# Expert-phase gather ring resized, and the row-start table for expert tiles recomputed

A Trainium2 kernel in raw Bass, reviewed for correctness before it was run.

## The reference

~~~python
import numpy as np
import jax
import jax.numpy as jnp
def _softmax(x, axis=-1):
    return jax.nn.softmax(x, axis=axis)
def _gelu(x):
    return jax.nn.gelu(x, approximate=True)
def _silu(x):
    return jax.nn.silu(x)
def _sigmoid(x):
    return jax.nn.sigmoid(x)
def _layernorm(x, axis=-1, eps=1e-05):
    m = jnp.mean(x, axis=axis, keepdims=True)
    v = jnp.var(x, axis=axis, keepdims=True)
    return (x - m) / jnp.sqrt(v + eps)
def _scatter_add(tgt, idx, src, axis=0):
    return tgt.at[idx].add(src)
def _segment_sum(src, seg, n):
    return jax.ops.segment_sum(src, seg, n)
kernel_name = 'mk_decoder_preln_d1_seqx_r8_be996e'
def setup_inputs(seed: int=0):
    np.random.seed(seed)
    _w = jnp.asarray
    def _rec_inputs():
        import jax
        import jax.numpy as jnp
        _rk = jax.random.key(seed)
        x = -0.0003929 + 0.9999 * jax.random.normal(jax.random.fold_in(_rk, 1), (32, 64, 256), jnp.float32)
        _lenS = 64 - jax.random.randint(jax.random.fold_in(_rk, 7), (32,), 0, max(1, 64 // 4) + 1, jnp.int32)
        _lenS2 = 64 - jax.random.randint(jax.random.fold_in(_rk, 8), (32,), 0, max(1, 64 // 4) + 1, jnp.int32)
        _ctx_2048P = jax.random.normal(jax.random.fold_in(_rk, 11), (32, 16, 256), jnp.float32)
        _ctx_2048c = jax.random.dirichlet(jax.random.fold_in(_rk, 511), 0.3 * jnp.ones((16,), jnp.float32), (32, 64))
        _ctx_2048t = jnp.einsum('bsk,bkd->bsd', _ctx_2048c, _ctx_2048P)
        _ctx_2048t = _ctx_2048t * jax.lax.rsqrt(jnp.mean(jnp.square(_ctx_2048t)) + 1e-12) * 0.953939
        ctx_2048 = 2.81802e-05 + 1.00001 * (_ctx_2048t + 0.3 * jax.random.normal(jax.random.fold_in(_rk, 611), (32, 64, 256), jnp.float32))
        return (x, ctx_2048)
    x, ctx_2048 = _rec_inputs()
    def _L0_attn_setup():
        import jax, jax.numpy as jnp
        import numpy as np
        EMBED_DIM = 256
        NUM_HEADS = 16
        HEAD_DIM = EMBED_DIM // NUM_HEADS
        GROUP = 32
        NEG = -1000000000.0
        def _s2_attn(x, Wq, bq, Wk, bk, Wv, bv):
            B, N, C = x.shape
            H, hd, gs = (NUM_HEADS, HEAD_DIM, GROUP)
            G = N // gs
            half = H // 2
            def heads(t):
                return t.reshape(B, N, H, hd).transpose(0, 2, 1, 3)
            q = heads(x @ Wq.T + bq)
            k = heads(x @ Wk.T + bk)
            v = heads(x @ Wv.T + bv)
            def shift(t, s):
                return jnp.concatenate([t[:, :half], jnp.roll(t[:, half:], s, axis=2)], axis=1)
            q, k, v = (shift(q, -(gs // 2)), shift(k, -(gs // 2)), shift(v, -(gs // 2)))
            qg = q.reshape(B, H, G, gs, hd)
            kg = k.reshape(B, H, G, gs, hd)
            vg = v.reshape(B, H, G, gs, hd)
            scores = jnp.einsum('bhgqd,bhgkd->bhgqk', qg, kg) / np.sqrt(hd).astype(x.dtype)
            causal = jnp.triu(jnp.ones((gs, gs), bool), 1)
            scores = jnp.where(causal, NEG, scores)
            attn = jax.nn.softmax(scores, axis=-1)
            out = jnp.einsum('bhgqk,bhgkd->bhgqd', attn, vg).reshape(B, H, N, hd)
            out = shift(out, gs // 2)
            return out.transpose(0, 2, 1, 3).reshape(B, N, C)
        key = jax.random.key(seed)
        ks = jax.random.split(key, 4)
        B, N, C = (2, 1024, EMBED_DIM)
        s = 1.0 / np.sqrt(C).astype(np.float32)
        return {'x': jax.random.normal(ks[0], (B, N, C), jnp.float32), 'Wq': jax.random.normal(ks[1], (C, C), jnp.float32) * s, 'bq': jnp.zeros((C,), jnp.float32), 'Wk': jax.random.normal(ks[2], (C, C), jnp.float32) * s, 'bk': jnp.zeros((C,), jnp.float32), 'Wv': jax.random.normal(ks[3], (C, C), jnp.float32) * s, 'bv': jnp.zeros((C,), jnp.float32)}
    _L0_attn_all = _L0_attn_setup()
    _L0_attn_in = {k: v for k, v in _L0_attn_all.items() if k in ('Wq', 'bq', 'Wk', 'bk', 'Wv', 'bv')}
    del _L0_attn_all
    def _L0_xattn_setup():
        import jax, jax.numpy as jnp
        import numpy as np
        NUM_HEADS = 8
        def _proj(W, x):
            return jnp.einsum('oi,bin->bon', W, x)
        def _split_heads(x, h):
            B, D, N = x.shape
            return x.reshape(B, D, h, N // h).transpose(2, 0, 1, 3)
        def _mha(XQ, XK, XV, Wq, Wk, Wv, Wo):
            B, D, N = XQ.shape
            h = NUM_HEADS
            Nh = N // h
            q = _split_heads(_proj(Wq, XQ), h)
            k = _split_heads(_proj(Wk, XK), h)
            v = _split_heads(_proj(Wv, XV), h)
            scores = jnp.einsum('hbdn,hben->hbde', q, k) / jnp.sqrt(jnp.asarray(Nh, q.dtype))
            p = jax.nn.softmax(scores, axis=-1)
            out = jnp.einsum('hbde,hben->hbdn', p, v)
            attn_heads = out.transpose(1, 2, 0, 3).reshape(B, D, N)
            return _proj(Wo, XQ - attn_heads)
        key = jax.random.key(seed)
        ks = jax.random.split(key, 7)
        B, D, N = (16, 64, 256)
        sc = 1.0 / np.sqrt(D)
        return {'X_Query': jax.random.normal(ks[0], (B, D, N), jnp.float32), 'X_Key': jax.random.normal(ks[1], (B, D, N), jnp.float32), 'X_Value': jax.random.normal(ks[2], (B, D, N), jnp.float32), 'W_q': jax.random.normal(ks[3], (D, D), jnp.float32) * sc, 'W_k': jax.random.normal(ks[4], (D, D), jnp.float32) * sc, 'W_v': jax.random.normal(ks[5], (D, D), jnp.float32) * sc, 'W_o': jax.random.normal(ks[6], (D, D), jnp.float32) * sc}
    _L0_xattn_all = _L0_xattn_setup()
    _L0_xattn_in = {k: v for k, v in _L0_xattn_all.items() if k in ('W_q', 'W_k', 'W_v', 'W_o')}
    del _L0_xattn_all
    def _L0_ffn_setup():
        import jax, jax.numpy as jnp
        import numpy as np
        NUM_EXPERTS = 8
        TOP_K = 2
        EMB = 256
        MLP = 512
        B, S = (4, 128)
        key = jax.random.key(seed)
        ks = jax.random.split(key, 5)
        scale_x = 1.0
        return {'x': jax.random.normal(ks[0], (B, S, EMB), dtype=jnp.float32), 'gate_kernel': jax.random.normal(ks[1], (EMB, NUM_EXPERTS), dtype=jnp.float32) / np.sqrt(EMB), 'w0_kernel': jax.random.normal(ks[2], (NUM_EXPERTS, EMB, MLP), dtype=jnp.float32) / np.sqrt(EMB), 'w1_kernel': jax.random.normal(ks[3], (NUM_EXPERTS, EMB, MLP), dtype=jnp.float32) / np.sqrt(EMB), 'wo_kernel': jax.random.normal(ks[4], (NUM_EXPERTS, MLP, EMB), dtype=jnp.float32) / np.sqrt(MLP)}
    _L0_ffn_all = _L0_ffn_setup()
    _L0_ffn_in = {k: v for k, v in _L0_ffn_all.items() if k in ('gate_kernel', 'w0_kernel', 'w1_kernel', 'wo_kernel')}
    del _L0_ffn_all
    return {'x': x, 'ctx_2048': ctx_2048, 'L0_attn_Wq': _L0_attn_in['Wq'], 'L0_attn_bq': _L0_attn_in['bq'], 'L0_attn_Wk': _L0_attn_in['Wk'], 'L0_attn_bk': _L0_attn_in['bk'], 'L0_attn_Wv': _L0_attn_in['Wv'], 'L0_attn_bv': _L0_attn_in['bv'], 'L0_xattn_W_q': _L0_xattn_in['W_q'], 'L0_xattn_W_k': _L0_xattn_in['W_k'], 'L0_xattn_W_v': _L0_xattn_in['W_v'], 'L0_xattn_W_o': _L0_xattn_in['W_o'], 'L0_ffn_gate_kernel': _L0_ffn_in['gate_kernel'], 'L0_ffn_w0_kernel': _L0_ffn_in['w0_kernel'], 'L0_ffn_w1_kernel': _L0_ffn_in['w1_kernel'], 'L0_ffn_wo_kernel': _L0_ffn_in['wo_kernel']}
def reference(x, ctx_2048, L0_attn_Wq, L0_attn_bq, L0_attn_Wk, L0_attn_bk, L0_attn_Wv, L0_attn_bv, L0_xattn_W_q, L0_xattn_W_k, L0_xattn_W_v, L0_xattn_W_o, L0_ffn_gate_kernel, L0_ffn_w0_kernel, L0_ffn_w1_kernel, L0_ffn_wo_kernel):
    import jax
    import jax.numpy as jnp
    def _L0_attn_ref(x, Wq, bq, Wk, bk, Wv, bv):
        import jax, jax.numpy as jnp
        import numpy as np
        EMBED_DIM = 256
        NUM_HEADS = 16
        HEAD_DIM = EMBED_DIM // NUM_HEADS
        GROUP = 32
        NEG = -1000000000.0
        def _s2_attn(x, Wq, bq, Wk, bk, Wv, bv):
            B, N, C = x.shape
            H, hd, gs = (NUM_HEADS, HEAD_DIM, GROUP)
            G = N // gs
            half = H // 2
            def heads(t):
                return t.reshape(B, N, H, hd).transpose(0, 2, 1, 3)
            q = heads(x @ Wq.T + bq)
            k = heads(x @ Wk.T + bk)
            v = heads(x @ Wv.T + bv)
            def shift(t, s):
                return jnp.concatenate([t[:, :half], jnp.roll(t[:, half:], s, axis=2)], axis=1)
            q, k, v = (shift(q, -(gs // 2)), shift(k, -(gs // 2)), shift(v, -(gs // 2)))
            qg = q.reshape(B, H, G, gs, hd)
            kg = k.reshape(B, H, G, gs, hd)
            vg = v.reshape(B, H, G, gs, hd)
            scores = jnp.einsum('bhgqd,bhgkd->bhgqk', qg, kg) / np.sqrt(hd).astype(x.dtype)
            causal = jnp.triu(jnp.ones((gs, gs), bool), 1)
            scores = jnp.where(causal, NEG, scores)
            attn = jax.nn.softmax(scores, axis=-1)
            out = jnp.einsum('bhgqk,bhgkd->bhgqd', attn, vg).reshape(B, H, N, hd)
            out = shift(out, gs // 2)
            return out.transpose(0, 2, 1, 3).reshape(B, N, C)
        return _s2_attn(x, Wq, bq, Wk, bk, Wv, bv)
    def _L0_xattn_ref(X_Query, X_Key, X_Value, W_q, W_k, W_v, W_o):
        import jax, jax.numpy as jnp
        import numpy as np
        NUM_HEADS = 8
        def _proj(W, x):
            return jnp.einsum('oi,bin->bon', W, x)
        def _split_heads(x, h):
            B, D, N = x.shape
            return x.reshape(B, D, h, N // h).transpose(2, 0, 1, 3)
        def _mha(XQ, XK, XV, Wq, Wk, Wv, Wo):
            B, D, N = XQ.shape
            h = NUM_HEADS
            Nh = N // h
            q = _split_heads(_proj(Wq, XQ), h)
            k = _split_heads(_proj(Wk, XK), h)
            v = _split_heads(_proj(Wv, XV), h)
            scores = jnp.einsum('hbdn,hben->hbde', q, k) / jnp.sqrt(jnp.asarray(Nh, q.dtype))
            p = jax.nn.softmax(scores, axis=-1)
            out = jnp.einsum('hbde,hben->hbdn', p, v)
            attn_heads = out.transpose(1, 2, 0, 3).reshape(B, D, N)
            return _proj(Wo, XQ - attn_heads)
        return _mha(X_Query, X_Key, X_Value, W_q, W_k, W_v, W_o)
    def _L0_ffn_ref(x, gate_kernel, w0_kernel, w1_kernel, wo_kernel):
        import jax, jax.numpy as jnp
        import numpy as np
        NUM_EXPERTS = 8
        TOP_K = 2
        EMB = 256
        MLP = 512
        B, S = (4, 128)
        gate_logits = jnp.einsum('bsd,de->bse', x, gate_kernel)
        top_k_weights, top_k_indices = jax.lax.top_k(gate_logits, TOP_K)
        top_k_weights = jax.nn.softmax(top_k_weights.astype(jnp.float32), axis=-1).astype(x.dtype)
        one_hot = jax.nn.one_hot(top_k_indices, NUM_EXPERTS, dtype=x.dtype)
        combine = jnp.einsum('bsk,bske->bse', top_k_weights, one_hot)
        h0 = jnp.einsum('bsd,edm->bsem', x, w0_kernel)
        h1 = jnp.einsum('bsd,edm->bsem', x, w1_kernel)
        inter = jax.nn.silu(h0) * h1
        out = jnp.einsum('bse,bsem,emd->bsd', combine, inter, wo_kernel)
        return out
    x = x + _L0_attn_ref(_layernorm(x, axis=-1), L0_attn_Wq, L0_attn_bq, L0_attn_Wk, L0_attn_bk, L0_attn_Wv, L0_attn_bv)
    x = x + _L0_xattn_ref(_layernorm(x, axis=-1), ctx_2048, ctx_2048, L0_xattn_W_q, L0_xattn_W_k, L0_xattn_W_v, L0_xattn_W_o)
    x = x + _L0_ffn_ref(_layernorm(x, axis=-1), L0_ffn_gate_kernel, L0_ffn_w0_kernel, L0_ffn_w1_kernel, L0_ffn_wo_kernel)
    return x
_drawn_inputs = setup_inputs
def setup_inputs(seed=0):
    import zlib
    import numpy as np
    out = dict(_drawn_inputs(seed))
    spreads = {'L0_attn_bq': (0.0, 0.1), 'L0_attn_bk': (0.0, 0.1), 'L0_attn_bv': (0.0, 0.1)}
    factors = {}
    for name, (base, spread) in spreads.items():
        noise = np.random.default_rng([zlib.crc32(name.encode()), seed]).standard_normal(out[name].shape)
        drawn = base * np.exp(spread * noise) if base else spread * noise
        out[name] = jnp.asarray(drawn.astype(out[name].dtype))
    for name, factor in factors.items():
        out[name] = (out[name] * factor).astype(out[name].dtype)
    return out
~~~

## The kernel before

This version failed with a data race:

~~~text
RaceCondition: Single-core race (core 0)
WRITE(VA2F) without proper synchronization with prior op READ(VA2F) which is PE instruction #2700, but this WRITE is only synchronized with PE instructions through #2698. The current op is SDMA packets on HWDGE queue of SP (qSPDynamicHW) engines 0,1,2,3,4,5,6,7,8,9,10,11,12,13,14,15 (#51 on engine 0).
Prior Instruction I-4909 :  PE Matmult wait:S[q_xg0]>=16 out=[dt.float32@ps_set+3584:[[4096, 128], [1, 128]]] in=[dt.float32@CP_set:[[778, 128], [1, 128]], dt.float32@VA2F_set:[[1584, 128], [1, 128]]] start_tensor_calc=True stop_tensor_calc=True is_transpose=True tile_size=(128, 128) tile_position=(0, 0) 
Current Instruction I-5037 :  SP DMACopy out=[dt.float32@VA2F_set:[[1584, 128], [1, 260]], R64[SP_bcreg0_lo:SP_bcreg0_hi]] in=[dt.float32@xs_scratch_set:R[SP_tmp_5035][[260, 128], [1, 260]], R64[SP_bcreg0_lo:SP_bcreg0_hi]] queue=qSPDynamicHW mode=Copy oob_is_err=True cce_op=AluOpType.bypass single_packet=False ant_dge_precooked=True  update:S[q_xg0]+=16
~~~

~~~python
import concourse.bass as bass
from concourse import mybir
from contextlib import ExitStack
F32 = mybir.dt.float32
I32 = mybir.dt.int32
U32 = mybir.dt.uint32
ALU = mybir.AluOpType
ACT = mybir.ActivationFunctionType
AX = mybir.AxisListType.X
NT = 16
D = 256
NE = 8
MLP = 512
CAP = 2048 + 128
NS = 39
RW = 260
NTOK = 2048
NEG4 = -4.0e9
EPS = 1e-5
C_ID, C_ROLL, C_UNROLL, C_LTRI, C_ONES = 0, 128, 256, 384, 512
C_MASK8, C_CAUSAL, C_REV, C_EBASE, C_LE, C_EIDX, C_PIDX, C_MHALF, C_PADB = 640, 648, 680, 688, 696, 760, 768, 769, 770
CW = 778
W_QKV, W_X, W_G, W_B = 0, 1536, 2176, 2192
WW = 2196
class Eng:
    def __init__(self, eng, sem):
        self.e, self.sem, self.n, self.seen = eng, sem, 0, {}
    def wait(self, *tags):
        for t in tags:
            if t is None:
                continue
            if isinstance(t, list):
                self.wait(*t)
                continue
            sem, val = t
            if self.seen.get(sem.name, 0) < val:
                self.e.wait_ge(sem, val)
                self.seen[sem.name] = val
    def done(self, ins):
        self.n += 1
        ins.then_inc(self.sem, 1)
        return (self.sem, self.n)
class Banks:
    def __init__(self, tensor):
        self.t, self.i, self.last = tensor, 0, [None] * 8
    def take(self, eng):
        b = self.i % 8
        self.i += 1
        eng.wait(self.last[b])
        return b, self.t[:, b, :]
    def free(self, b, *tags):
        self.last[b] = list(tags)
def bc(ap, axis, n):
    a = ap.unsqueeze(axis)
    shape = list(a.shape)
    shape[axis] = n
    return a.broadcast_to(shape)
def program(nc, x, ctx, wpack, cpack, ipack, bvrow, w0, w1, wo, out):
    es = ExitStack()
    with es:
        def sb(name, shape, dt=F32):
            return es.enter_context(nc.sbuf_tensor(name, shape, dt))
        def sem(name):
            return es.enter_context(nc.semaphore(name))
        XS = nc.dram_tensor("xs_scratch", (NE * CAP, RW), F32, kind="Internal").ap()
        PS = es.enter_context(nc.psum_tensor("ps", [128, 8, 512], F32))
        banks = Banks(PS)
        X = sb("X", [128, NT, D])
        CTX = sb("CTX", [128, 5, D])
        CP = sb("CP", [128, CW])
        IP = sb("IP", [128, 17], I32)
        WP = sb("WP", [128, WW])
        BV = sb("BV", [128, D])
        W0 = sb("W0", [128, NE * 1024])
        W1 = sb("W1", [128, NE * 1024])
        WO = sb("WO", [128, NE * 1024])
        ST = sb("ST", [128, NT, 3, 6])
        MV = sb("MV", [128, NT, 3, 2])
        RS = sb("RS", [128, NT, 3, 2])
        XN = sb("XN", [128, 2, D])
        XT = sb("XT", [128, 2, 4, 128])
        QKF = sb("QKF", [128, 1024])
        QK = QKF[:, :].rearrange("p (r j n) -> p r j n", r=2, j=4)
        VA = sb("VA", [128, 3, 16, 17])
        KBDF = sb("KBDF", [128, 2048])
        KBD = KBDF[:, :].rearrange("p (c h n) -> p c h n", c=2, h=8)
        S1 = sb("S1", [128, 2, 512])
        M1 = sb("M1", [128, 2, 16])
        PT = sb("PT", [128, 2, 512])
        RD = sb("RD", [128, 2, 16])
        OS = sb("OS", [128, 2, 16, 16])
        XN2 = sb("XN2", [128, 4, D])
        QT2 = sb("QT2", [128, 2, 128])
        KB2F = sb("KB2F", [128, 1024])
        KB2 = KB2F[:, :].rearrange("p (c h e) -> p c h e", c=4, h=4)
        VA2F = sb("VA2F", [128, 3 * 528])
        VA2 = VA2F[:, :].rearrange("p (r s h d) -> p r s h d", r=3, s=2, h=8)
        S2 = sb("S2", [128, 2, 512])
        M2 = sb("M2", [128, 2, 8])
        PT2 = sb("PT2", [128, 2, 512])
        RD2 = sb("RD2", [128, 2, 8])
        AO = sb("AO", [128, 2, D])
        XA = sb("XA", [128, 8, RW])
        XT3 = sb("XT3", [128, 2, 2, 128])
        L = sb("L", [128, NT, 8])
        G = sb("G", [128, 2, 11, 4, 8])
        G1 = sb("G1", [128, 4, 11, 4])
        TE = sb("TE", [128, 48])
        WS = sb("WS", [128, 2, 4])
        ACC = sb("ACC", [128, NT + 1, 8])
        IDX = sb("IDX", [128, 2, NT], U32)
        PADROW = sb("PADROW", [128, RW])
        TB = sb("TB", [128, 24, 8])
        TL = sb("TL", [128, 64])
        TI = sb("TI", [128, 4, 8], I32)
        PADI = sb("PADI", [128, 8], U32)
        TAB = sb("TAB", [128, 2], I32)
        XG = VA2F[:, 0:4 * RW].rearrange("p (r n) -> p r n", r=4)
        XGT = S2[:, 0, :].rearrange("p (r k n) -> p r k n", r=2, k=2)
        SG = KBDF[:, 0:1024].rearrange("p (r n) -> p r n", r=2)
        GG = KBDF[:, 1024:2048].rearrange("p (r n) -> p r n", r=2)
        GT = KB2F[:, 0:1024].rearrange("p (r k n) -> p r k n", r=2, k=4)
        Y = QKF[:, 0:768].rearrange("p (r n) -> p r n", r=3)
        PE = Eng(nc.tensor, sem("s_pe"))
        AC = Eng(nc.scalar, sem("s_act"))
        DV = Eng(nc.vector, sem("s_dve"))
        PO = Eng(nc.gpsimd, sem("s_pool"))
        SP = Eng(nc.sync, sem("s_sp"))
        v, a, p, t_, s = nc.vector, nc.scalar, nc.gpsimd, nc.tensor, nc.sync
        T = {}
        def load(name, dst, src):
            q = sem("d_" + name)
            s.dma_start(dst, src).then_inc(q, 16)
            T[name] = (q, 16)
        def cp(c, n):
            return CP[:, c:c + n]
        ident, roll, unroll = cp(C_ID, 128), cp(C_ROLL, 128), cp(C_UNROLL, 128)
        xv = x.rearrange("(g j p) d -> g p j d", p=128, j=4)
        cv = ctx.rearrange("(i p) d -> i p d", p=128)
        load("x0", X[:, 0:4, :], xv[0])
        load("cp", CP[:, :], cpack)
        load("wp", WP[:, :], wpack)
        load("bv", BV[0:1, :], bvrow)
        for i in range(5):
            load(f"ctx{i}", CTX[:, i, :], cv[i])
        load("ip", IP[:, :], ipack)
        for g in range(1, 4):
            load(f"x{g}", X[:, 4 * g:4 * g + 4, :], xv[g])
        for nm, wt, src in (("w0", W0, w0), ("w1", W1, w1)):
            for e in range(0, NE, 4):
                load(f"{nm}_{e}", wt[:, e * 1024:(e + 4) * 1024].rearrange("p (e k m) -> p e k m", e=4, k=2),
                     src[e:e + 4].rearrange("e (k p) m -> p e k m", p=128))
        for e in range(0, NE, 4):
            load(f"wo_{e}", WO[:, e * 1024:(e + 4) * 1024].rearrange("p (e j d) -> p e j d", e=4, j=4),
                 wo[e:e + 4].rearrange("e (j p) d -> p e j d", p=128))
        T["va1"] = PO.done(p.memset(VA[:, :, :, 16:17], 1.0))
        T["va2"] = PO.done(p.memset(VA2[:, :, :, :, 32:33], 1.0))
        T["kb2"] = PO.done(p.memset(KB2[:, :, :, :], 0.0))
        T["acc", -1] = PO.done(p.memset(ACC[:, 0, :], 0.0))
        T["pad0"] = PO.done(p.memset(PADROW[:, :], 0.0))
        PO.wait(T["ip"], T["pad0"])
        T["pad"] = PO.done(p.tensor_copy(PADROW[:, 259:260].bitcast(I32), IP[:, 16:17]))
        T["xa0"] = PO.done(p.memset(XA[:, :, 256:RW], 0.0))
        PE.wait(T["cp"], T["bv"])
        b, bk = banks.take(PE)
        tag = PE.done(t_.matmul(bk[:, 0:D], CP[0:1, C_ONES:C_ONES + 128], BV[0:1, :], start=True, stop=True))
        DV.wait(tag)
        T["bvb"] = DV.done(v.tensor_copy(BV[:, :], bk[:, 0:D]))
        banks.free(b, T["bvb"])
        def ln_stats(i, k, *deps):
            DV.wait(*deps)
            tag = DV.done(v.bn_stats(ST[:, i, k, :], X[:, i, :]))
            DV.wait(tag)
            tag = DV.done(v.bn_aggr(MV[:, i, k, :], ST[:, i, k, :]))
            PO.wait(tag, T["cp"])
            tag = PO.done(p.tensor_scalar(RS[:, i, k, 0:1], MV[:, i, k, 1:2], EPS, None, ALU.add))
            PO.wait(tag)
            T["rs", i, k] = PO.done(p.tensor_tensor(RS[:, i, k, 1:2], RS[:, i, k, 0:1], cp(C_MHALF, 1), ALU.pow))
        def normed(dst, i, k, *deps):
            DV.wait(T["rs", i, k], *deps)
            return DV.done(v.tensor_scalar(dst, X[:, i, :], MV[:, i, k, 0:1], RS[:, i, k, 1:2],
                                           ALU.subtract, ALU.mult))
        def a0(i):
            ln_stats(i, 0, T[f"x{i // 4}"])
        def a1(i):
            T["xn", i] = normed(XN[:, i % 2, :], i, 0, T.get(("tr", i - 2)))
        def a2(i):
            xn = XN[:, i % 2, :]
            b, bk = banks.take(PE)
            PE.wait(T["xn", i], T["cp"])
            for c, (k, m) in enumerate(((0, ident), (1, ident), (0, roll), (1, roll))):
                ins = t_.transpose(bk[:, c * 128:(c + 1) * 128], xn[:, k * 128:(k + 1) * 128], m)
            T["tr", i] = PE.done(ins)
            AC.wait(T["tr", i], T.get(("qkv", i - 2)))
            T["xt", i] = AC.done(a.copy(XT[:, i % 2, :, :].rearrange("p c n -> p (c n)"), bk))
            banks.free(b, T["xt", i])
        def a3(i):
            xt, r = XT[:, i % 2, :, :], i % 2
            PE.wait(T["xt", i], T["wp"])
            b, bk = banks.take(PE)
            for j in range(4):
                c = j % 2
                for k in range(2):
                    o = W_QKV + k * 768 + (j // 2) * 256 + c * 128
                    ins = t_.matmul(bk[:, j * 128:(j + 1) * 128], WP[:, o:o + 128], xt[:, 2 * c + k, :],
                                    start=(k == 0), stop=(k == 1))
            qk = PE.done(ins)
            b2, bk2 = banks.take(PE)
            for c in range(2):
                for k in range(2):
                    o = W_QKV + k * 768 + 512 + c * 128
                    ins = t_.matmul(bk2[:, c * 128:(c + 1) * 128], xt[:, 2 * c + k, :], WP[:, o:o + 128],
                                    start=(k == 0), stop=(k == 1))
            T["qkv", i] = PE.done(ins)
            DV.wait(qk, T["wp"], T.get(("s1", i - 2)), T.get(("kbd", i - 2)))
            T["qk", i] = DV.done(v.tensor_tensor(QK[:, r, :, :], bk.rearrange("p (j n) -> p j n", j=4),
                                                 bc(WP[:, W_B:W_B + 4], 2, 128), ALU.add))
            banks.free(b, T["qk", i])
            DV.wait(T["qkv", i], T["bvb"], T["va1"], T.get(("pv", i - 3)))
            T["va", i] = DV.done(v.tensor_tensor(VA[:, i % 3, :, 0:16],
                                                 bk2[:, 0:D].rearrange("p (h d) -> p h d", h=16),
                                                 BV[:, :].rearrange("p (h d) -> p h d", h=16), ALU.add))
            banks.free(b2, T["va", i])
            PO.wait(T["qk", i], T["cp"], T.get(("s1", i - 1)))
            for c in range(2):
                T["kbd", i] = PO.done(p.tensor_tensor(KBD[:, c, :, :], bc(QK[:, r, 2 + c, :], 1, 8),
                                                      bc(cp(C_MASK8, 8), 2, 128), ALU.mult))
        def a4(i):
            r = i % 2
            b, bk = banks.take(PE)
            PE.wait(T["qk", i], T["kbd", i])
            for c in range(2):
                for w in range(4):
                    ins = t_.matmul(bk[32 * w:32 * w + 32, c * 256:(c + 1) * 256], QK[:, r, c, 32 * w:32 * w + 32],
                                    KBD[:, c, :, 32 * w:32 * w + 32], start=True, stop=True)
            T["s1", i] = PE.done(ins)
            s1 = S1[:, r, :].rearrange("p (h k) -> p h k", h=16)
            DV.wait(T["s1", i], T.get(("pt", i - 2)))
            tag = DV.done(v.tensor_tensor(s1, bk.rearrange("p (h k) -> p h k", h=16),
                                          bc(cp(C_CAUSAL, 32), 1, 16), ALU.add))
            banks.free(b, tag)
            DV.wait(tag, T.get(("sub", i - 2)))
            tag = DV.done(v.tensor_reduce(M1[:, r, :], s1, AX, ALU.max))
            PO.wait(tag)
            T["sub", i] = PO.done(p.tensor_tensor(s1, s1, bc(M1[:, r, :], 2, 32), ALU.subtract))
            AC.wait(T["sub", i])
            T["exp", i] = AC.done(a.activation(S1[:, r, :], S1[:, r, :], ACT.Exp, scale=0.25))
        def a5(i):
            DV.wait(T["exp", i], T.get(("pv", i - 2)))
            T["pt", i] = DV.done(v.transpose(PT[:, i % 2, :], S1[:, i % 2, :]))
        def a6(i):
            r = i % 2
            b, bk = banks.take(PE)
            PE.wait(T["pt", i], T["va", i])
            for h in range(16):
                for w in range(4):
                    q = slice(32 * w, 32 * w + 32)
                    ins = t_.matmul(bk[q, h * 17:(h + 1) * 17], PT[q, r, h * 32:(h + 1) * 32],
                                    VA[q, i % 3, h, :], start=True, stop=True)
            T["pv", i] = PE.done(ins)
            o = bk[:, 0:272].rearrange("p (h d) -> p h d", h=16)
            DV.wait(T["pv", i], T.get(("os", i - 2)))
            tag = DV.done(v.reciprocal(RD[:, r, :], o[:, :, 16]))
            DV.wait(tag, T.get(("perm", i - 2)), T.get(("x2a", i - 2)))
            T["os", i] = DV.done(v.tensor_tensor(OS[:, r, :, :], o[:, :, 0:16], bc(RD[:, r, :], 2, 16), ALU.mult))
            banks.free(b, T["os", i])
        def a7(i):
            r = i % 2
            b, bk = banks.take(PE)
            PE.wait(T["os", i])
            T["perm", i] = PE.done(t_.matmul(bk[:, 0:128], unroll,
                                             OS[:, r, 8:16, :].rearrange("p h d -> p (h d)"), start=True, stop=True))
            PO.wait(T["os", i], T["xn", i])
            T["x2a", i] = PO.done(p.tensor_tensor(X[:, i, 0:128], X[:, i, 0:128],
                                                  OS[:, r, 0:8, :].rearrange("p h d -> p (h d)"), ALU.add))
            DV.wait(T["perm", i], T["xn", i])
            tag = DV.done(v.tensor_tensor(X[:, i, 128:256], X[:, i, 128:256], bk[:, 0:128], ALU.add))
            banks.free(b, tag)
            ln_stats(i, 1, tag, T["x2a", i])
        def a8(i):
            T["xn2", i] = normed(XN2[:, i % 4, :], i, 1, T.get(("df", i - 4)))
        def a9(i):
            r = i % 2
            xn2 = XN2[:, i % 4, :]
            PE.wait(T["xn2", i], T[f"ctx{i}"], T["wp"])
            b, bk = banks.take(PE)
            for c in range(2):
                t_.matmul(bk[:, 256 + c * 128:256 + (c + 1) * 128], CTX[:, i % 5, c * 128:(c + 1) * 128],
                          WP[:, W_X + 128:W_X + 256], start=True, stop=True)
            for c in range(2):
                ins = t_.matmul(bk[:, c * 128:(c + 1) * 128], xn2[:, c * 128:(c + 1) * 128],
                                WP[:, W_X:W_X + 128], start=True, stop=True)
            qk2 = PE.done(ins)
            b2, bk2 = banks.take(PE)
            for c in range(2):
                ins = t_.matmul(bk2[:, c * 256:(c + 1) * 256], WP[:, W_X + (2 + c) * 128:W_X + (3 + c) * 128],
                                CTX[:, i % 5, :], start=True, stop=True)
            v2 = PE.done(ins)
            T["qkv2", i] = v2
            AC.wait(qk2, T["kb2"], T.get(("s2", i - 1)))
            T["qt2", i] = AC.done(a.copy(QT2[:, :, :].rearrange("p c n -> p (c n)"), bk[:, 0:256]))
            for h in range(4):
                q = slice(32 * h, 32 * h + 32)
                T["kbd2", i] = AC.done(a.copy(KB2[q, :, h, :],
                                              bk[q, 256:512].rearrange("p (cb e) -> p cb e", cb=4)))
            banks.free(b, T["kbd2", i])
            AC.wait(v2, T["va2"], T.get(("pv2", i - 3)))
            T["vv2", i] = AC.done(a.copy(VA2[:, i % 3, :, :, 0:32],
                                         bk2.rearrange("p (s h d) -> p s h d", s=2, h=8)))
            banks.free(b2, T["vv2", i])
        def b0(i):
            r = i % 2
            b, bk = banks.take(PE)
            PE.wait(T["qt2", i], T["kbd2", i])
            for c in range(2):
                for bb in range(2):
                    ins = t_.matmul(bk[64 * bb:64 * bb + 64, c * 256:(c + 1) * 256],
                                    QT2[:, c, 64 * bb:64 * bb + 64],
                                    KB2[:, 2 * c + bb, :, :].rearrange("p h e -> p (h e)"), start=True, stop=True)
            T["s2", i] = PE.done(ins)
            sv = bk.rearrange("p (h e) -> p h e", h=8)
            DV.wait(T["s2", i], T.get(("sub2", i - 2)))
            tag = DV.done(v.tensor_reduce(M2[:, r, :], sv, AX, ALU.max))
            DV.wait(tag, T.get(("pt2", i - 2)))
            T["sub2", i] = DV.done(v.tensor_tensor(S2[:, r, :].rearrange("p (h e) -> p h e", h=8), sv,
                                                   bc(M2[:, r, :], 2, 64), ALU.subtract))
            banks.free(b, T["sub2", i])
            AC.wait(T["sub2", i])
            T["exp2", i] = AC.done(a.activation(S2[:, r, :], S2[:, r, :], ACT.Exp, scale=32.0 ** -0.5))
        def b1(i):
            DV.wait(T["exp2", i], T.get(("pv2", i - 2)))
            T["pt2", i] = DV.done(v.transpose(PT2[:, i % 2, :], S2[:, i % 2, :]))
        def b2(i):
            r = i % 2
            b, bk = banks.take(PE)
            PE.wait(T["pt2", i], T["vv2", i])
            for h in range(8):
                for e2 in range(2):
                    for w in range(4):
                        q = slice(32 * w, 32 * w + 32)
                        ins = t_.matmul(bk[q, h * 33:(h + 1) * 33],
                                        PT2[q, r, h * 64 + e2 * 32:h * 64 + e2 * 32 + 32],
                                        VA2[q, i % 3, 0 if e2 == w % 2 else 1, h, :], start=(e2 == 0), stop=(e2 == 1))
            T["pv2", i] = PE.done(ins)
            o = bk[:, 0:264].rearrange("p (h d) -> p h d", h=8)
            DV.wait(T["pv2", i], T.get(("ao", i - 2)))
            tag = DV.done(v.reciprocal(RD2[:, r, :], o[:, :, 32]))
            DV.wait(tag, T.get(("wo", i - 2)))
            T["ao", i] = DV.done(v.tensor_tensor(AO[:, r, :].rearrange("p (h d) -> p h d", h=8), o[:, :, 0:32],
                                                 bc(RD2[:, r, :], 2, 32), ALU.mult))
            banks.free(b, T["ao", i])
            PO.wait(T["ao", i])
            T["df", i] = PO.done(p.tensor_tensor(AO[:, r, :], XN2[:, i % 4, :], AO[:, r, :], ALU.subtract))
        def b3(i):
            b, bk = banks.take(PE)
            PE.wait(T["df", i])
            T["wo", i] = PE.done(t_.matmul(bk[:, 0:D], WP[:, W_X + 512:W_X + 640], AO[:, i % 2, :],
                                           start=True, stop=True))
            DV.wait(T["wo", i], T["xn2", i])
            T["x3", i] = DV.done(v.tensor_tensor(X[:, i, :], X[:, i, :], bk[:, 0:D], ALU.add))
            banks.free(b, T["x3", i])
            ln_stats(i, 2, T["x3", i])
            SP.wait(T["x3", i])
            s.dma_start(out[128 * i:128 * i + 128, :], X[:, i, :]).then_inc(q_out, 16)
        def b4(i):
            T["xn3", i] = normed(XA[:, i % 8, 0:D], i, 2, T.get(("scat", i // 4 - 2)), T["xa0"])
        def b5(i):
            b, bk = banks.take(PE)
            PE.wait(T["xn3", i])
            for k in range(2):
                ins = t_.transpose(bk[:, k * 128:(k + 1) * 128], XA[:, i % 8, k * 128:(k + 1) * 128], ident)
            tag = PE.done(ins)
            AC.wait(tag, T.get(("lg", i - 2)))
            T["xt3", i] = AC.done(a.copy(XT3[:, i % 2, :, :].rearrange("p k n -> p (k n)"), bk[:, 0:256]))
            banks.free(b, T["xt3", i])
        def b6(i):
            b, bk = banks.take(PE)
            PE.wait(T["xt3", i])
            for k in range(2):
                ins = t_.matmul(bk[:, 0:8], XT3[:, i % 2, k, :], WP[:, W_G + 8 * k:W_G + 8 * k + 8],
                                start=(k == 0), stop=(k == 1))
            T["lg", i] = PE.done(ins)
            DV.wait(T["lg", i])
            T["l", i] = DV.done(v.tensor_copy(L[:, i, :], bk[:, 0:8]))
            banks.free(b, T["l", i])
        q_sc = [sem(f"q_sc{g}") for g in range(5)]
        q_out = sem("q_out")
        def dv(ins_waits, make):
            DV.wait(*ins_waits)
            return DV.done(make())
        def chosen(lg, m, eq, c, r, sel, dep):
            tag = dv([dep], lambda: v.tensor_reduce(m, lg, AX, ALU.max))
            tag = dv([tag], lambda: v.tensor_tensor(eq, lg, bc(m, 2, 8), ALU.is_equal))
            tag = dv([tag], lambda: v.tensor_tensor(c, eq, bc(cp(C_REV, 8), 1, 4), ALU.mult))
            tag = dv([tag], lambda: v.tensor_reduce(r, c, AX, ALU.max))
            return dv([tag], lambda: v.tensor_tensor(sel, c, bc(r, 2, 8), ALU.is_equal))
        def route(g):
            lg = L[:, 4 * g:4 * g + 4, :]
            eq1, c1, sel1, l2, eq2, c2, sel2, ss, rk, t1, t2 = (G[:, g % 2, k, :, :] for k in range(11))
            m1, r1, m2, r2, d, ex, den, w1_, w2_, p1, p2 = (G1[:, g, k, :] for k in range(11))
            s1 = chosen(lg, m1, eq1, c1, r1, sel1, T["l", 4 * g + 3])
            tag = dv([s1], lambda: v.scalar_tensor_tensor(l2, sel1, -3.0e38, lg, ALU.mult, ALU.add))
            s2 = chosen(l2, m2, eq2, c2, r2, sel2, tag)
            tag = dv([], lambda: v.tensor_tensor(d, m2, m1, ALU.subtract))
            AC.wait(tag)
            e = AC.done(a.activation(ex, d, ACT.Exp))
            tag = dv([s2], lambda: v.tensor_tensor(ss, sel1, sel2, ALU.add))
            DV.wait(tag, T["acc", -1])
            for j in range(4):
                i = 4 * g + j
                DV.wait(T["acc", i - 1])
                T["acc", i] = DV.done(v.tensor_tensor(ACC[:, i + 1, :], ACC[:, i, :], ss[:, j, :], ALU.add))
            b, bk = banks.take(PE)
            PE.wait(T["acc", 4 * g + 3])
            t_.matmul(bk[:, 0:32], cp(C_LTRI, 128), ss.rearrange("p j e -> p (j e)"), start=True, stop=False)
            rank = PE.done(t_.matmul(bk[:, 0:32], cp(C_ONES, 128),
                                     ACC[:, 4 * g:4 * g + 4, :].rearrange("p j e -> p (j e)"),
                                     start=False, stop=True))
            tag = dv([e], lambda: v.tensor_scalar(den, ex, 1.0, None, ALU.add))
            w1t = dv([tag], lambda: v.reciprocal(w1_, den))
            w2t = dv([w1t], lambda: v.tensor_tensor(w2_, ex, w1_, ALU.mult))
            tag = dv([rank], lambda: v.tensor_tensor(rk, bk[:, 0:32].rearrange("p (j e) -> p j e", j=4),
                                                     bc(cp(C_EBASE, 8), 1, 4), ALU.add))
            banks.free(b, tag)
            for k, (sel, tt, pp) in enumerate(((sel1, t1, p1), (sel2, t2, p2))):
                x1 = dv([tag], lambda: v.tensor_tensor(tt, rk, sel, ALU.mult))
                x1 = dv([x1], lambda: v.tensor_reduce(pp, tt, AX, ALU.add))
                idx = dv([x1], lambda: v.tensor_copy(IDX[:, k, 4 * g:4 * g + 4], pp))
            o = 4 * (g % 2)
            PO.wait(w1t, w2t, idx, T["ip"], T["xa0"], T.get(("scat", g - 2)))
            PO.wait(T["xn3", 4 * g + 3])
            PO.done(p.tensor_copy(XA[:, o:o + 4, 256], w1_))
            PO.done(p.tensor_copy(XA[:, o:o + 4, 257], w2_))
            PO.done(p.tensor_copy(XA[:, o:o + 4, 258], r1))
            PO.wait(PO.done(p.tensor_copy(XA[:, o:o + 4, 259].bitcast(I32), IP[:, 4 * g:4 * g + 4])))
            for j in range(4):
                for k in range(2):
                    p.indirect_dma_start(XS, bass.IndirectOffsetOnAxis(IDX[:, k, 4 * g + j:4 * g + j + 1], 0),
                                         XA[:, o + j, :], None).then_inc(q_sc[g], 16)
            T["scat", g] = (q_sc[g], 128)
        stages = [a0, a1, a2, a3, a4, a5, a6, a7, a8, a9, b0, b1, b2, b3, b4, b5, b6]
        ns = len(stages)
        for it in range(NT + ns):
            for k in reversed(range(ns)):
                i = it - k
                if 0 <= i < NT:
                    stages[k](i)
            i = it - ns
            if i >= 0 and i % 4 == 3:
                route(i // 4)
            i = it - 9
            if 0 <= i < NT - 5:
                SP.wait(T["qkv2", i])
                load(f"ctx{i + 5}", CTX[:, i % 5, :], cv[i + 5])
        b, bk = banks.take(PE)
        PE.wait(T["acc", NT - 1])
        tag = PE.done(t_.matmul(bk[:, 0:8], cp(C_ONES, 128), ACC[:, NT, :], start=True, stop=True))
        tb = [TB[:, k, :] for k in range(24)]
        n = tb[0]
        nt = dv([tag], lambda: v.tensor_copy(n, bk[:, 0:8]))
        banks.free(b, nt)
        padi = dv([nt], lambda: v.tensor_tensor(PADI[:, :], n, cp(C_PADB, 8), ALU.add))
        PO.wait(padi, T["pad"])
        for e in range(NE):
            p.indirect_dma_start(XS, bass.IndirectOffsetOnAxis(PADI[:, e:e + 1], 0), PADROW[:, :],
                                 None).then_inc(q_sc[4], 16)
        T["scat", 4] = (q_sc[4], 128)
        SP.wait(T["pad"])
        s.dma_start(out[NTOK:NTOK + 128, :], PADROW[:, 0:D]).then_inc(q_out, 16)
        T["out"] = (q_out, 16 * (NT + 1))
        ni, nu, sh, fl_i = (TI[:, k, :] for k in range(4))
        fl, c, cumi, cex, le, ge, oh, t3, t4 = tb[1:10]
        tag = dv([nt], lambda: v.tensor_copy(ni, n))
        f1 = dv([tag], lambda: v.tensor_scalar(fl_i, ni, 7, None, ALU.logical_shift_right))
        tag = dv([nt], lambda: v.tensor_scalar(nu, n, 127.0, None, ALU.add))
        tag = dv([tag], lambda: v.tensor_scalar(sh, nu, 7, None, ALU.logical_shift_right))
        f1 = dv([f1], lambda: v.tensor_copy(fl, fl_i))
        tag = dv([tag], lambda: v.tensor_copy(c, sh))
        CL = TB[:, 16:24, :]
        tag = dv([tag], lambda: v.tensor_tensor(CL, bc(c, 1, 8), cp(C_LE, 64).rearrange("p (f e) -> p f e", f=8),
                                                ALU.mult))
        tag = dv([tag], lambda: v.tensor_reduce(cumi, CL, AX, ALU.add))
        tag = dv([tag], lambda: v.tensor_tensor(cex, cumi, c, ALU.subtract))
        pidx = cp(C_PIDX, 1)
        tag = dv([tag], lambda: v.tensor_scalar(ge, cumi, pidx, None, ALU.is_le))
        E0, E1, cx, fx, l0, l1, rw0, rw1, eo = (TL[:, k:k + 1] for k in range(9))
        tag = dv([tag], lambda: v.tensor_reduce(E0, ge, AX, ALU.add))
        et = dv([tag], lambda: v.tensor_scalar(E1, E0, 7.0, None, ALU.min))
        tag = dv([et], lambda: v.tensor_scalar(oh, cp(C_EIDX, 8), E1, None, ALU.is_equal))
        x1 = dv([tag], lambda: v.tensor_tensor(t3, oh, cex, ALU.mult))
        x2 = dv([tag, f1], lambda: v.tensor_tensor(t4, oh, fl, ALU.mult))
        x1 = dv([x1], lambda: v.tensor_reduce(cx, t3, AX, ALU.add))
        x2 = dv([x2], lambda: v.tensor_reduce(fx, t4, AX, ALU.add))
        x1 = dv([x1], lambda: v.tensor_tensor(l0, pidx, cx, ALU.subtract))
        x1 = dv([x1, x2], lambda: v.tensor_tensor(l1, l0, fx, ALU.min))
        x1 = dv([x1], lambda: v.tensor_scalar(rw0, l1, 128.0, None, ALU.mult))
        x2 = dv([et], lambda: v.tensor_scalar(eo, E1, float(CAP), None, ALU.mult))
        x1 = dv([x1, x2], lambda: v.tensor_tensor(TAB[:, 1:2], rw0, eo, ALU.add))
        T["tab"] = dv([et, x1], lambda: v.tensor_scalar(TAB[:, 0:1], E1, 1024.0, None, ALU.mult))
        rev = TL[:, 16:17]
        tag = dv([et], lambda: v.tensor_scalar(rev, E1, -1.0, 8.0, ALU.mult, ALU.add))
        b, bk = banks.take(PE)
        PE.wait(tag)
        tag = PE.done(t_.matmul(bk[:, 0:NS], rev.broadcast_to([128, 128]), ident[:, 0:NS], start=True, stop=True))
        T["te"] = dv([tag], lambda: v.tensor_copy(TE[:, 0:NS], bk[:, 0:NS]))
        banks.free(b, T["te"])
        q_xg = [sem(f"q_xg{k}") for k in range(4)]
        q_add = sem("q_add")
        eoff = {}
        SP.wait(T["tab"], *[T["scat", g] for g in range(5)])
        PE.wait(T["tab"], *[T[f"{w}_{e}"] for w in ("w0", "w1", "wo") for e in (0, 4)])
        def f0(j):
            SP.wait(T.get(("add", j - 4)))
            row = s.value_load(TAB[j:j + 1, 1:2], min_val=0, max_val=NE * CAP - 128)
            s.dma_start(XG[:, j % 4, :], XS[bass.ds(row, 128), :]).then_inc(q_xg[j % 4], 16)
            T["xg", j] = (q_xg[j % 4], 16 * (j // 4 + 1))
        def f1_(j):
            b, bk = banks.take(PE)
            PE.wait(T["xg", j])
            for k in range(2):
                ins = t_.transpose(bk[:, k * 128:(k + 1) * 128], XG[:, j % 4, k * 128:(k + 1) * 128], ident)
            tag = PE.done(ins)
            AC.wait(tag, T.get(("h", j - 2)))
            T["xgt", j] = AC.done(a.copy(XGT[:, j % 2, :, :].rearrange("p k n -> p (k n)"), bk[:, 0:256]))
            banks.free(b, T["xgt", j])
        def f2(j):
            r = j % 2
            eoff[j] = t_.value_load(TAB[j:j + 1, 0:1], min_val=0, max_val=7 * 1024)
            PE.wait(T["xgt", j])
            hs = []
            for wt in (W0, W1):
                b, bk = banks.take(PE)
                for k in range(2):
                    ins = t_.matmul(bk, XGT[:, r, k, :], wt[:, bass.ds(eoff[j] + k * MLP, MLP)],
                                    start=(k == 0), stop=(k == 1))
                hs.append((b, bk, PE.done(ins)))
            T["h", j] = hs[1][2]
            AC.wait(hs[0][2], T.get(("gg", j - 2)))
            sg = AC.done(a.activation(SG[:, r, :], hs[0][1], ACT.Silu))
            banks.free(hs[0][0], sg)
            DV.wait(sg, hs[1][2], T.get(("gtr", j - 2)))
            T["gg", j] = DV.done(v.tensor_tensor(GG[:, r, :], SG[:, r, :], hs[1][1], ALU.mult))
            banks.free(hs[1][0], T["gg", j])
        def f3(j):
            r = j % 2
            b, bk = banks.take(PE)
            PE.wait(T["gg", j])
            for k in range(4):
                ins = t_.transpose(bk[:, k * 128:(k + 1) * 128], GG[:, r, k * 128:(k + 1) * 128], ident)
            T["gtr", j] = PE.done(ins)
            DV.wait(T["gtr", j], T.get(("y", j - 2)))
            T["gt", j] = DV.done(v.tensor_copy(GT[:, r, :, :].rearrange("p k n -> p (k n)"), bk))
            banks.free(b, T["gt", j])
        def f4(j):
            r = j % 2
            b, bk = banks.take(PE)
            PE.wait(T["gt", j])
            for k in range(4):
                ins = t_.matmul(bk[:, 0:D], GT[:, r, k, :], WO[:, bass.ds(eoff[j] + k * D, D)],
                                start=(k == 0), stop=(k == 3))
            T["y", j] = PE.done(ins)
            xm, ws, ec = XG[:, j % 4, 256:259], WS[:, r, :], TE[:, j:j + 1]
            DV.wait(T["xg", j], T["te"], T.get(("yw", j - 2)))
            t1 = DV.done(v.tensor_scalar(ws[:, 0:1], xm[:, 2:3], ec, xm[:, 0:1], ALU.is_equal, ALU.mult))
            t2 = DV.done(v.tensor_scalar(ws[:, 1:2], xm[:, 2:3], ec, xm[:, 1:2], ALU.not_equal, ALU.mult))
            DV.wait(t1, t2)
            t3 = DV.done(v.tensor_tensor(ws[:, 2:3], ws[:, 0:1], ws[:, 1:2], ALU.add))
            AC.wait(T["y", j], t3, T.get(("add", j - 3)))
            T["yw", j] = tag = AC.done(a.mul(Y[:, j % 3, :], bk[:, 0:D], ws[:, 2:3]))
            banks.free(b, tag)
            PO.wait(tag, T["xg", j], T["out"], T.get(("add", j - 1)))
            p.indirect_dma_start(out, bass.IndirectOffsetOnAxis(XG[:, j % 4, 259:260].bitcast(U32), 0),
                                 Y[:, j % 3, :], None, compute_op=ALU.add).then_inc(q_add, 16)
            T["add", j] = (q_add, 16 * (j + 1))
        fst = [f0, None, f1_, f2, f3, f4]
        for it in range(NS + len(fst)):
            for k in reversed(range(len(fst))):
                if fst[k] is not None and 0 <= it - k < NS:
                    fst[k](it - k)
        s.wait_ge(q_add, 16 * NS)
        s.wait_ge(q_out, 16 * (NT + 1))
def constants():
    import numpy as np
    c = np.zeros((128, CW), np.float32)
    r = np.arange(128)
    nat = (r // 64) * 64 + (r % 64 + 16) % 64
    c[:, C_ID:C_ID + 128] = np.eye(128)
    c[nat, C_ROLL + r] = 1.0
    c[r, C_UNROLL + nat] = 1.0
    c[:, C_LTRI:C_LTRI + 128] = r[:, None] < r[None, :]
    c[:, C_ONES:C_ONES + 128] = 1.0
    c[:, C_MASK8:C_MASK8 + 8] = (r // 16)[:, None] == np.arange(8)
    c[:, C_CAUSAL:C_CAUSAL + 32] = np.where(np.arange(32)[None, :] > (r % 32)[:, None], NEG4, 0.0)
    c[:, C_REV:C_REV + 8] = 8 - np.arange(8)
    c[:, C_EBASE:C_EBASE + 8] = CAP * np.arange(8)
    c[:, C_LE:C_LE + 64] = (np.arange(8)[None, :] <= np.arange(8)[:, None]).reshape(1, 64)
    c[:, C_EIDX:C_EIDX + 8] = np.arange(8)
    c[:, C_PIDX] = r
    c[:, C_MHALF] = -0.5
    c[:, C_PADB:C_PADB + 8] = CAP * np.arange(8)[None, :] + r[:, None]
    ip = np.concatenate([np.arange(NTOK).reshape(16, 128).T, NTOK + r[:, None]], axis=1).astype(np.int32)
    return c, np.ascontiguousarray(ip)
def kernel(**inputs):
    import numpy as np
    import concourse.bacc as bacc
    from concourse import mybir as mb
    from concourse.bass_utils import run_bass_kernel_spmd as run
    f = {k: np.asarray(a) for k, a in inputs.items()}
    wp = np.zeros((128, WW), np.float32)
    qkv = np.concatenate([f["L0_attn_Wq"].T, f["L0_attn_Wk"].T, f["L0_attn_Wv"].T], axis=1)
    wp[:, W_QKV:W_QKV + 1536] = qkv.reshape(2, 128, 768).transpose(1, 0, 2).reshape(128, 1536)
    swap = np.concatenate([np.arange(32, 64), np.arange(32)])
    wv = f["L0_xattn_W_v"].T
    for k, w in enumerate((f["L0_xattn_W_q"].T, f["L0_xattn_W_k"].T, wv, wv[:, swap], f["L0_xattn_W_o"].T)):
        o = W_X + 128 * k
        wp[0:64, o:o + 64] = w
        wp[64:128, o + 64:o + 128] = w
    wp[:, W_G:W_G + 16] = f["L0_ffn_gate_kernel"].reshape(2, 128, 8).transpose(1, 0, 2).reshape(128, 16)
    for k, n in enumerate(("L0_attn_bq", "L0_attn_bk")):
        wp[:, W_B + 2 * k:W_B + 2 * k + 2] = f[n].reshape(2, 128).T
    cpk, ipk = constants()
    arrays = {
        "x": f["x"].reshape(NTOK, D), "ctx": f["ctx_2048"].reshape(NTOK, D), "wpack": wp, "cpack": cpk, "ipack": ipk,
        "bvrow": f["L0_attn_bv"].reshape(1, D), "w0": f["L0_ffn_w0_kernel"], "w1": f["L0_ffn_w1_kernel"],
        "wo": f["L0_ffn_wo_kernel"],
    }
    arrays = {"in_" + k: np.ascontiguousarray(a) for k, a in arrays.items()}
    nc = bacc.Bacc("TRN2", target_bir_lowering=False, num_devices=1)
    args = [nc.dram_tensor(k, a.shape, mb.dt.from_np(a.dtype), kind="ExternalInput").ap() for k, a in arrays.items()]
    o = nc.dram_tensor("out_0", (NTOK + 128, D), mb.dt.float32, kind="ExternalOutput").ap()
    program(nc, *args, o)
    r = run(nc, [arrays], core_ids=[0])
    return r.results[0]["out_0"][0:NTOK].reshape(32, 64, D)
~~~

## The change

The expert phase streams 39 tiles of 128 routed rows through a ring of SBUF slots laid over the finished cross-attention buffer `VA2F`. The ring grows from four to six slots, with one semaphore per slot. Each refill then waits for the scatter-add of the tile that last used the slot, and that scatter-add is already in the program when the refill is written. The row-start table is also shortened: a tile starts at `min(128 * local index, count)`, so surplus tiles land on the zero pad rows behind the last expert's real rows.

~~~diff
--- before.py
+++ after.py
@@ -114,9 +114,9 @@
         TL = sb("TL", [128, 64])
         TI = sb("TI", [128, 4, 8], I32)
         PADI = sb("PADI", [128, 8], U32)
         TAB = sb("TAB", [128, 2], I32)
-        XG = VA2F[:, 0:4 * RW].rearrange("p (r n) -> p r n", r=4)
+        XG = VA2F[:, 0:6 * RW].rearrange("p (r n) -> p r n", r=6)
         XGT = S2[:, 0, :].rearrange("p (r k n) -> p r k n", r=2, k=2)
         SG = KBDF[:, 0:1024].rearrange("p (r n) -> p r n", r=2)
         GG = KBDF[:, 1024:2048].rearrange("p (r n) -> p r n", r=2)
         GT = KB2F[:, 0:1024].rearrange("p (r k n) -> p r k n", r=2, k=4)
@@ -467,34 +467,30 @@
         T["scat", 4] = (q_sc[4], 128)
         SP.wait(T["pad"])
         s.dma_start(out[NTOK:NTOK + 128, :], PADROW[:, 0:D]).then_inc(q_out, 16)
         T["out"] = (q_out, 16 * (NT + 1))
-        ni, nu, sh, fl_i = (TI[:, k, :] for k in range(4))
-        fl, c, cumi, cex, le, ge, oh, t3, t4 = tb[1:10]
-        tag = dv([nt], lambda: v.tensor_copy(ni, n))
-        f1 = dv([tag], lambda: v.tensor_scalar(fl_i, ni, 7, None, ALU.logical_shift_right))
+        nu, sh = (TI[:, k, :] for k in range(2))
+        c, cumi, cex, ge, oh, t3, t4 = tb[1:8]
         tag = dv([nt], lambda: v.tensor_scalar(nu, n, 127.0, None, ALU.add))
         tag = dv([tag], lambda: v.tensor_scalar(sh, nu, 7, None, ALU.logical_shift_right))
-        f1 = dv([f1], lambda: v.tensor_copy(fl, fl_i))
         tag = dv([tag], lambda: v.tensor_copy(c, sh))
         CL = TB[:, 16:24, :]
         tag = dv([tag], lambda: v.tensor_tensor(CL, bc(c, 1, 8), cp(C_LE, 64).rearrange("p (f e) -> p f e", f=8),
                                                 ALU.mult))
         tag = dv([tag], lambda: v.tensor_reduce(cumi, CL, AX, ALU.add))
         tag = dv([tag], lambda: v.tensor_tensor(cex, cumi, c, ALU.subtract))
         pidx = cp(C_PIDX, 1)
         tag = dv([tag], lambda: v.tensor_scalar(ge, cumi, pidx, None, ALU.is_le))
-        E0, E1, cx, fx, l0, l1, rw0, rw1, eo = (TL[:, k:k + 1] for k in range(9))
+        E0, E1, cx, fx, l0, rw0, eo = (TL[:, k:k + 1] for k in range(7))
         tag = dv([tag], lambda: v.tensor_reduce(E0, ge, AX, ALU.add))
         et = dv([tag], lambda: v.tensor_scalar(E1, E0, 7.0, None, ALU.min))
         tag = dv([et], lambda: v.tensor_scalar(oh, cp(C_EIDX, 8), E1, None, ALU.is_equal))
         x1 = dv([tag], lambda: v.tensor_tensor(t3, oh, cex, ALU.mult))
-        x2 = dv([tag, f1], lambda: v.tensor_tensor(t4, oh, fl, ALU.mult))
+        x2 = dv([tag], lambda: v.tensor_tensor(t4, oh, n, ALU.mult))
         x1 = dv([x1], lambda: v.tensor_reduce(cx, t3, AX, ALU.add))
         x2 = dv([x2], lambda: v.tensor_reduce(fx, t4, AX, ALU.add))
         x1 = dv([x1], lambda: v.tensor_tensor(l0, pidx, cx, ALU.subtract))
-        x1 = dv([x1, x2], lambda: v.tensor_tensor(l1, l0, fx, ALU.min))
-        x1 = dv([x1], lambda: v.tensor_scalar(rw0, l1, 128.0, None, ALU.mult))
+        x1 = dv([x1, x2], lambda: v.scalar_tensor_tensor(rw0, l0, 128.0, fx, ALU.mult, ALU.min))
         x2 = dv([et], lambda: v.tensor_scalar(eo, E1, float(CAP), None, ALU.mult))
         x1 = dv([x1, x2], lambda: v.tensor_tensor(TAB[:, 1:2], rw0, eo, ALU.add))
         T["tab"] = dv([et, x1], lambda: v.tensor_scalar(TAB[:, 0:1], E1, 1024.0, None, ALU.mult))
         rev = TL[:, 16:17]
@@ -503,23 +499,23 @@
         PE.wait(tag)
         tag = PE.done(t_.matmul(bk[:, 0:NS], rev.broadcast_to([128, 128]), ident[:, 0:NS], start=True, stop=True))
         T["te"] = dv([tag], lambda: v.tensor_copy(TE[:, 0:NS], bk[:, 0:NS]))
         banks.free(b, T["te"])
-        q_xg = [sem(f"q_xg{k}") for k in range(4)]
+        q_xg = [sem(f"q_xg{k}") for k in range(6)]
         q_add = sem("q_add")
         eoff = {}
         SP.wait(T["tab"], *[T["scat", g] for g in range(5)])
         PE.wait(T["tab"], *[T[f"{w}_{e}"] for w in ("w0", "w1", "wo") for e in (0, 4)])
         def f0(j):
-            SP.wait(T.get(("add", j - 4)))
+            SP.wait(T.get(("add", j - 6)))
             row = s.value_load(TAB[j:j + 1, 1:2], min_val=0, max_val=NE * CAP - 128)
-            s.dma_start(XG[:, j % 4, :], XS[bass.ds(row, 128), :]).then_inc(q_xg[j % 4], 16)
-            T["xg", j] = (q_xg[j % 4], 16 * (j // 4 + 1))
+            s.dma_start(XG[:, j % 6, :], XS[bass.ds(row, 128), :]).then_inc(q_xg[j % 6], 16)
+            T["xg", j] = (q_xg[j % 6], 16 * (j // 6 + 1))
         def f1_(j):
             b, bk = banks.take(PE)
             PE.wait(T["xg", j])
             for k in range(2):
-                ins = t_.transpose(bk[:, k * 128:(k + 1) * 128], XG[:, j % 4, k * 128:(k + 1) * 128], ident)
+                ins = t_.transpose(bk[:, k * 128:(k + 1) * 128], XG[:, j % 6, k * 128:(k + 1) * 128], ident)
             tag = PE.done(ins)
             AC.wait(tag, T.get(("h", j - 2)))
             T["xgt", j] = AC.done(a.copy(XGT[:, j % 2, :, :].rearrange("p k n -> p (k n)"), bk[:, 0:256]))
             banks.free(b, T["xgt", j])
@@ -558,9 +554,9 @@
             for k in range(4):
                 ins = t_.matmul(bk[:, 0:D], GT[:, r, k, :], WO[:, bass.ds(eoff[j] + k * D, D)],
                                 start=(k == 0), stop=(k == 3))
             T["y", j] = PE.done(ins)
-            xm, ws, ec = XG[:, j % 4, 256:259], WS[:, r, :], TE[:, j:j + 1]
+            xm, ws, ec = XG[:, j % 6, 256:259], WS[:, r, :], TE[:, j:j + 1]
             DV.wait(T["xg", j], T["te"], T.get(("yw", j - 2)))
             t1 = DV.done(v.tensor_scalar(ws[:, 0:1], xm[:, 2:3], ec, xm[:, 0:1], ALU.is_equal, ALU.mult))
             t2 = DV.done(v.tensor_scalar(ws[:, 1:2], xm[:, 2:3], ec, xm[:, 1:2], ALU.not_equal, ALU.mult))
             DV.wait(t1, t2)
@@ -568,9 +564,9 @@
             AC.wait(T["y", j], t3, T.get(("add", j - 3)))
             T["yw", j] = tag = AC.done(a.mul(Y[:, j % 3, :], bk[:, 0:D], ws[:, 2:3]))
             banks.free(b, tag)
             PO.wait(tag, T["xg", j], T["out"], T.get(("add", j - 1)))
-            p.indirect_dma_start(out, bass.IndirectOffsetOnAxis(XG[:, j % 4, 259:260].bitcast(U32), 0),
+            p.indirect_dma_start(out, bass.IndirectOffsetOnAxis(XG[:, j % 6, 259:260].bitcast(U32), 0),
                                  Y[:, j % 3, :], None, compute_op=ALU.add).then_inc(q_add, 16)
             T["add", j] = (q_add, 16 * (j + 1))
         fst = [f0, None, f1_, f2, f3, f4]
         for it in range(NS + len(fst)):
~~~

## The check

The check is the build for the chip, then a run in the instruction-level simulator with its race detector on. The run must end, and the outputs must be finite and agree with the reference within bounds. The ways it can end:

A. it passes
B. a data race: two accesses to the same memory (SBUF, PSUM or DRAM) that nothing orders, a PSUM bank conflict among them
C. a semaphore race: a wait that different increments can meet, or an increment or clear that is not ordered with a wait and can change what the wait sees
D. deadlock or hang: instructions wait on each other for ever, whether the build finds the cycle, the simulator stops, or the run times out
E. NaN or inf turns up in an output or on the way
F. wrong values: finite, but they differ from the reference by more than the check allows
G. a read of memory that was never written or still holds another tile's data, or an access out of bounds
H. the build refuses the kernel: no space, an operand or instruction that the hardware rules do not allow, or a check of the builder such as low-precision accumulation
I. the chip stops the program with an error

## The review, before the run

**Ring reuse, the failure of the previous version.** Stages are written in reverse per iteration: f4(it-5), f3(it-4), f2(it-3), f1_(it-2), f0(it). With four slots, f0(4) was written at it=4 and ("add",0) at it=5. `T.get` therefore returned None and no wait was emitted.

With six slots, f0(6) is written at it=6, after f4(0) at it=5. In general add(j-6) is written at it=j-1, so `SP.wait(T.get(("add", j - 6)))` is real for every j>=6.

That wait covers every reader of the slot:
- The add is issued after `PO.wait(tag, T["xg", j], ...)`, where tag is yw on ScalarE.
- yw waited for `T["y", j]`, which is later on PE than the transposes of XG.
- yw also waited for t3, which follows the two DVE reads of `xm`.
- The index column is read by the add itself.

**Space and first use.** 6*260 = 1560 columns fit in 1584. The two new slots cover old VA2 columns 1040 to 1559. SP waited for `T["tab"]` on DVE, which follows DVE's wait for pv2(15). That orders the PE reads, ScalarE writes and Pool memset of VA2.

**Other `T.get` waits in the expert phase.** Each tag exists when its wait is written:
- h(j-2) is written at it=j+1 and used at j+2.
- gg(j-2) is written at j+1 and used at j+3.
- gtr(j-2) is written at j+2 and used at j+3.
- y(j-2) is written at j+3 and used at j+4.
- yw(j-2) is written at j+3, add(j-3) at j+2 and add(j-1) at j+4; all are used at j+5.

**Semaphores.** `q_xg[j % 6]` reaches 16*(j//6+1). Its next increment comes only after add(j), so PE, DVE and Pool have passed their waits. `q_add` has one DMA outstanding, because each add waits for the one before. `q_out` is waited on only at its total, 17*16. Each `q_sc` gets 8*16 = 128. About 48 semaphores are used.

**Deadlock.** Every wait names a tag already written, and each engine runs in that order, so no cycle exists. The expert phase takes five banks per iteration. Each is freed by its reader's tag in the same function.

**Other aliases.** XGT over S2, SG/GG over KBDF, GT over KB2F and Y over QKF are all first written behind PE work that follows `PE.wait(T["tab"], ...)`.

**Row table.** `scalar_tensor_tensor(rw0, l0, 128.0, fx, ALU.mult, ALU.min)` gives min(128*l0, n).
- A real tile has 128*l0 < n, so it ends no later than row n+126. Pad rows cover n to n+127.
- A surplus tile has E1=7 and l0 >= ceil(n7/128), so it starts at n7 and reads only pad rows, with weight 0 and indices 2048 to 2175. The old floor form would have added a partial tile again.
- The maximum start is 7*2176+2048 = 17280, equal to `max_val`. The tile count is at most floor((4096+8*127)/128) = 39 = NS.
- `tb[1:8]` unpacks seven names, TL seven and TI two. No removed name is still used.

**Scatter-add indices.** A token appears once per expert and pad indices are distinct, so no DMA repeats a row. The Trainium skill's DMA page says repeated rows in one accumulate lose addends; none occur. The wait on `T["out"]` puts all base writes first.

**Numerics and layout.** Roll and unroll permutations, causal windows, swapped V halves, the rank matmul, top-2 weights and the 8-E tag in TE all match the reference. Weight slices end at 7168+1024 = 8192. XS rows are fully written before the gathers, so no NaN source appears.

**Least trust.** The work behind f0(4) has little evidence from the earlier run, which stopped there: Silu, the register-offset weight slices and the accumulating scatter. Values from the earlier phases were never compared either. A near-tie in routing is possible but unlikely at fp32.

Chances: A 82%, B 4%, C 1%, D 2%, E 1%, F 6%, G 1%, H 2%, I 1%.

Forecast: A.

## The result

The version passed the check.

## Why

**What decides it.** Two runs are shown. The four-slot version stopped on a race on `VA2F`; the six-slot version passed. The change also rewrote the row table, so the pair does not test the ring alone, but the race report concerns only the ring.

**Why four slots raced.** The tool names a transpose that waited for `S[q_xg0]>=16`, the first fill of slot 0. Tile 0 is the only one with that wait, since tile 4 would wait for 32. The later write updates `q_xg0`, so it is a refill of the same slot.

The loop writes f0(j) at it=j and f4(j) at it=j+5. With four slots, `T.get(("add", j - 4))` was looked up at it=j, while that tag is stored at it=j+1. The lookup gave None for every j, and `Eng.wait` skips None without a word.

**Why six slots hold.** add(j-6) is stored at it=j-1, so `SP.wait(T.get(("add", j - 6)))` is a real wait from j=6 on. It covers all readers of the slot:
- The scatter-add reads the index column itself.
- It follows `PO.wait(tag, T["xg", j], ...)`, where tag is yw on ScalarE.
- yw follows `AC.wait(T["y", j], t3, ...)`. y comes after the transposes on PE, and t3 comes after the DVE reads of `xm`.

Five slots would also work by this count. `reversed` writes f4(j-5) before f0(j) within one iteration (not run).

**Space and counts.** 6*260 = 1560 fits in 3*528 = 1584; seven slots would need 1820. Each slot has its own semaphore, and its n-th fill is awaited at 16*n. With only four semaphores, tiles 0 and 4 (or 1 and 5) could be in flight on one count, and a wait could be met by the wrong fill (not run). One `j % 4` left behind in f4 would read another tile's weights or indices.

**First use of the ring.** `SP.wait(T["tab"], ...)` stands behind DVE work that waited for pv2(15), so the old readers of `VA2F` are finished.

**Row table.** `scalar_tensor_tensor(rw0, l0, 128.0, fx, ALU.mult, ALU.min)` gives min(128*l0, n). A real tile has 128*l0 < n and ends at row n+126 at most, inside the pad rows n to n+127. A surplus tile starts at n for expert 7 and reads pad rows only: weight 0, output rows 2048 to 2175.

The old form took min(l0, floor(n/128)) and then multiplied by 128. Wherever n7 is not a multiple of 128, a surplus tile would read expert 7's last partial tile again, with its real weights, and add it again. That follows from the code. The earlier run stopped at the race and never compared values.

**Not settled.** The pass does not show how many surplus tiles this input has, so it may exercise the row-table repair little or much. It does not show how close the outputs came to the bounds, nor whether the old row table alone would have failed.

## On a chip

No chip run is shown. The Trainium skill's page on ScalarE activation LUTs gives measured errors of up to 165 ULP for `exp`, and nothing shown tells whether the simulator evaluates `Exp` and `Silu` from the same tables; if it does not, a different `Exp` in the attention layers could pick another expert at a near-tie in the gate logits. Speed and the real overlap of the gathers with the scatter-adds are also left open.

## The review in hindsight

The forecast was right. The deciding step was to place each stage on an iteration and ask whether the tag existed when the wait was written: "add(j-6) is written at it=j-1". That explains the earlier race and shows it closed for every j; the larger slot count by itself would not show this. The review then ran the same test on the other `T.get` waits of the expert phase, so the fault could not simply reappear at the next lookup.

It also found a second effect of the edit, that the old floor form "would have added a partial tile again". The race report gives no hint of this. The claim rests on the code and was not run.

Its count of at most 39 tiles and its maximum start of 17280 against `max_val` check out. No real flaw stands out. The place it trusted least, the expert phase beyond the point where the earlier run stopped, was a fair choice, because no run shown had got past it.

## What to carry to other kernels

When a software-pipelined loop looks up its wait in a table and skips missing entries, count the iteration at which the tag is stored and the one at which it is looked up; a lookup that comes too early drops the wait silently. When a ring is resized, check together the slot index at every use, the distance of the refill wait, the space, and the semaphores, one per slot in flight, as the Trainium skill's page on DMA bandwidth and descriptors advises. After a run that stopped early, check the values by hand, before the stopping point as well as behind it, since that run compared none of them.
